# A change to a kernel

A Trainium2 kernel in raw Bass. Each change is traced through the code before it is run; then its result is given, and at the end why.

## The inputs

From the reference program:

~~~python
kernel_name = 'mk_decoder_postln_d1_seqx_r4_0f1b91'
~~~

The reference program's inputs, by name, type and shape:

~~~text
x: float32 [16, 256, 512]
ctx_2048: float32 [16, 256, 512]
L0_attn_Wq: float32 [512, 2048]
L0_attn_bq: float32 [2048]
L0_attn_Wk: float32 [512, 512]
L0_attn_bk: float32 [512]
L0_attn_Wv: float32 [512, 512]
L0_attn_bv: float32 [512]
L0_attn_Wo: float32 [2048, 512]
L0_attn_bo: float32 [512]
L0_xattn_w: float32 [512]
L0_xattn_u: float32 [512]
L0_ffn_W: float32 [512, 512]
L0_ffn_bias: float32 [512]
L0_ffn_rw1: float32 [64, 512]
L0_ffn_rb1: float32 [64]
L0_ffn_rw2: float32 [32, 64]
L0_ffn_rb2: float32 [32]
L0_ffn_A: float32 [16, 16, 512]
L0_ffn_B: float32 [16, 512, 16]
L0_ffn_gates: float32 [16]
~~~

## The kernel

This version passes the check below. Parts that the changes do not touch are left out, as marked.

~~~python
import numpy as np
import concourse.bass as bass
from concourse import mybir
from contextlib import ExitStack
BATCH, T, C = 16, 256, 512
H, HKV, HD = 16, 4, 128
P = 128
KC = C // P
TT = T // P
HALVES = 2
HEADS = H // HALVES
JL = HKV // HALVES
GROUP = H // HKV
EXP, RANK, HID = 16, 16, 64
ER = EXP * RANK // P
LW = EXP * RANK + HID
EPS = 1e-5
NEG = -1e38
MASKED = -3e38
SCALE = 1.0 / float(np.sqrt(H))
LEAD = 32.0
PAIRS = BATCH // 2
SEQ = []
for i in range(PAIRS):
    f = i % 2
    SEQ += [(f, 2 * i), (f, 2 * i + 1), (1 - f, 2 * i + 1), (1 - f, 2 * i)]
POS = len(SEQ)
ALL = POS * HEADS
FIRST_POS = {b: 4 * (b // 2) + b % 2 for b in range(BATCH)}
SECOND_POS = {b: 4 * (b // 2) + 3 - b % 2 for b in range(BATCH)}
XBUF = [(s % 4 in (1, 2)) ^ (s // 4 % 2) for s in range(POS)]
XBUF = [int(x) for x in XBUF]
def ro_buf(b):
    return b // 2 % 2 + 2 * (b % 2)
GOES_ON = [s % 4 == 1 for s in range(POS)]
READS = [sum(not GOES_ON[k] for k in range(s)) for s in range(POS)]
SWITCH = [s for s in range(1, POS) if SEQ[s][0] != SEQ[s - 1][0]]
L_S, L_T, L_PT, L_WO = 4, 5, 6, 9
L_NORM, L_SUM, L_Q, L_PV, L_OT = 5, 2, 3, 8, 9
L_ACC = HEADS - 1 + L_WO + 1
FIRST = -HEADS - 1
K_SWAP, K_SUM, K_SPLIT = 5, 7, 8
PW = 512
PK, PV, PQ, PO = 0, JL, JL + 2, JL + 2 + HEADS
NP = JL + 2 + 2 * HEADS
SPLIT_AT = [[-9, -8, -7, -6] + [h - 5 for h in range(HEADS)] + [h // 2 + 3 for h in range(HEADS)],
            [7, 8, 10, 11] + [h + 11 for h in range(HEADS)] + [h + 19 for h in range(HEADS)]]
RELOAD_AT = [-10, -9, -6, -5] + [h - 6 for h in range(HEADS)] + [h + 3 for h in range(HEADS)]
KEEP_AT = [-3, -3, -2, -2] + [h + 1 for h in range(HEADS)] + [h + 9 for h in range(HEADS)]
AHEAD = 2
TAIL_BATCH = [b for i in range(PAIRS) for b in (2 * i + 1, 2 * i)]
TAIL_AT = [t for i in range(PAIRS) for t in (32 * i + 33, 32 * i + 49)]
T_TURN, T_COPY = 2, 3
T_Y = 16
T_END = 20
LAST_SLOT = TAIL_AT[-1] + T_END
FFN_SPLIT_AT = [252 + i for i in range(2 * KC + ER)]
NF = len(FFN_SPLIT_AT)
STEPS = BATCH + 4
PARTS_AT = {250: [(0, 0)], 257: [(1, 1)], 258: [(1, 0)], 262: [(2, 0)], 263: [(2, 1)], 264: [(2, 2)]}
at = 9
for n, count in zip(range(265, 294), [1, 2, 2, 1, 1, 1, 1, 1, 1, 0, 1, 0] + [1, 1, 2, 1, 2, 1, 2, 1, 2, 1, 1, 1] + 5 * [1]):
    PARTS_AT[n] = [(at + k) // 3 for k in range(count)], [(at + k) % 3 for k in range(count)]
    PARTS_AT[n] = list(zip(*PARTS_AT[n]))
    at += count
FIRST_STEP_BEHIND = at // 3
def tail_of(n, lag):
    return TAIL_AT.index(n - lag) if n - lag in TAIL_AT else None
def head_of(n, lag):
    return n - lag if 0 <= n - lag < ALL else None
def pair_of(n, lag):
    i = n - lag
    return i // 2 if i % 2 == 0 and 0 <= i < ALL else None
def next_pos(n, m):
    s = (n - m) // HEADS + 1
    return s if (n - m) % HEADS == 0 and 0 <= s < POS else None
def extra_of(n):
    s, m = n // HEADS, n % HEADS
    kind, tile, s = {3: ("K", 0, s + 1), 5: ("K", 1, s + 1), 7: ("V", 0, s + 1), 1: ("V", 1, s)}.get(m, (None, 0, 0))
    return (kind, tile, s) if kind and 0 <= s < POS else None
UNITS = []
for n in range(FIRST, ALL):
    if n >= 0:
        UNITS.append(("Q", n, 0))
    if extra_of(n):
        UNITS.append(extra_of(n))
TURNS = []
for n in range(LAST_SLOT + 1):
    for t in range(TT):
        if tail_of(n, T_TURN + t) is not None:
            TURNS.append(("x1", tail_of(n, T_TURN + t), t))
        if tail_of(n, T_Y + t) is not None:
            TURNS.append(("y", tail_of(n, T_Y + t), t))
    for k, part in PARTS_AT.get(n, []):
        if k >= 3 and part == 0:
            TURNS.append(("w", k - 3, 0))
TURNS += [("w", f, 0) for f in range(BATCH) if ("w", f, 0) not in TURNS]
def decoder(nc, xt, xn, ctxt, wraw, bq, bk, bv, bo, wdec, ubon, wf, wl, wb, rw2,
            fbias, rb1, rb2, gates, cos_t, sin_t, mask_t, ident_t, iota_t, out):
    fp32, fr, u32 = mybir.dt.float32, mybir.dt.float32r, mybir.dt.uint32
    ALU, ACT = mybir.AluOpType, mybir.ActivationFunctionType
    ctx = ExitStack()
    with ctx:
        def sb(name, shape, dt=fp32):
            return ctx.enter_context(nc.sbuf_tensor(name, shape, dt))
        def sem(name):
            return ctx.enter_context(nc.semaphore(name))
        mixed = nc.dram_tensor("mixed", (BATCH, T, C), fp32, kind="Internal").ap()
        kept = nc.dram_tensor("kept", (HALVES, NP, P, 2 * PW), fp32, kind="Internal").ap()
        W = sb("W", [P, NP, 2, PW], fr)
        w_part = lambda piece, i: W[:, piece, i, :]
        wk_tile = lambda i, j, kc: W[:, PK + j, i, kc * HD:(kc + 1) * HD]
        wv_tile = lambda i, kc: W[:, PV + kc // 2, i, kc % 2 * JL * HD:(kc % 2 + 1) * JL * HD]
# ... lines 114 to 124 left out
        XR = sb("XR", [P, KC, T])
        X = [sb(f"X{i}", [P, 2, KC, T], fr) for i in "hl"]
        K = [sb(f"K{i}", [P, 2, JL, T], fr) for i in "hl"]
        V = [sb(f"V{i}", [P, 2, TT, JL * HD], fr) for i in "hl"]
        QB = sb("QB", [P, 2, T])
        SW = sb("SW", [P, 2, T])
        RC = sb("RC", [P, 2, 2, T])
        KB, KSW = XR[:, 0:2, :], XR[:, 2:4, :]
        KRC = sb("KRC", [P, JL, T])
        both = lambda table: table[:, :].rearrange("p (a t) -> p a t", a=1).to_broadcast([P, 2, T])
        Q = [sb(f"Q{i}", [P, 2, T], fr) for i in "hl"]
        S = sb("S", [P, 2, P + T])
        NM = sb("NM", [P, 2, TT])
        L = sb("L", [P, 2, TT])
        RL = sb("RL", [P, 2, TT])
        PT = [sb(f"PT{i}", [P, 4, P + T], fr) for i in "hl"]
        OT = [sb(f"OT{i}", [P, 2, 2, T], fr) for i in "hl"]
        RO = sb("RO", [P, 4, TT, C])
        KVT = sb("KVT", [P, 2, KC, T])
        KT, VT = KVT[:, 0, :, :], KVT[:, 1, :, :]
        stage = KVT[:, :, :, :].rearrange("p a k t -> p (a k t)").rearrange("p (s n) -> p s n", s=4)
        PS = sb("PS", [P, KC, T + 1])
        MX = PS
        QS = sb("QS", [P, KC, T + 1])
        A2 = sb("A2", [P, KC, T])
        E2 = sb("E2", [P, KC, T])
        ED = sb("ED", [P, KC, T])
        UW = sb("UW", [P, KC])
        EV = E2
        two = lambda a, h: a[:, 2 * h:2 * h + 2, :]
        ST = sb("ST", [P, 2, TT, 6])
        MV = sb("MV", [P, 2, TT, 2])
        VE = sb("VE", [P, 2, TT])
        RS = sb("RS", [P, 2, TT])
# ... lines 159 to 165 left out
        WL = (PQ + 1) * 2 * PW
# ... lines 167 to 169 left out
        FFN_FROM = [wl[:, k, :] for k in range(KC)] + [wf[:, k, :] for k in range(KC)] + [wb[:, r, :] for r in range(ER)]
        FFN_TO = [[t(i, k) for i in range(2)] for t, n in ((wl_tile, KC), (wf_tile, KC), (wd_tile, ER)) for k in range(n)]
        ffn_stage = lambda i: XR[:, i % 2 * 2:i % 2 * 2 + 2, :].rearrange("p k t -> p (k t)")[:, 0:LW if i < KC else C]
        flat = lambda a: a[:, :, :].rearrange("p a t -> p (a t)")
        XF = [RO[:, 2, :, :], RC[:, :, :, :].rearrange("p r a t -> p r (a t)")]
        X2B = [[RO[:, 0, t, :] for t in range(TT)], [flat(KRC), flat(S)[:, 256:256 + C]]]
        OUT = [tables[:, :].rearrange("p (a c) -> p a c", a=TT), XR[:, :, :].rearrange("p k t -> p (k t)").rearrange("p (a c) -> p a c", a=TT)]
        WX = QB[:, :, :]
        WT = [a[:, :, :] for a in Q]
        HST = SW[0:HID, 0, :]
        HB, HE = (SW[:, 1, a * P:(a + 1) * P].rearrange("p (a k) -> p a k", a=TT) for a in range(2))
        LOW = sb("LOW", [P, TT, EXP * RANK])
# ... lines 182 to 186 left out
        STF = sb("STF", [P, 2, TT, 6])
        MVF = sb("MVF", [P, 2, TT, 2])
        VEF = sb("VEF", [P, 2, TT])
        RSF = sb("RSF", [P, 2, TT])
        NMF = sb("NMF", [P, 2, TT])
        s_flat = S[:, :, :].rearrange("p a n -> p (a n)")
        cut = lambda at, n, k: s_flat[:, at:at + n].rearrange("p (a k) -> p a k", k=k)
        LG = cut(64, 32, EXP)
        M8, I8 = cut(96, 16, 8), cut(112, 16, 8)
        IX = cut(128, 16, 8).bitcast(u32)
        DM, EM, SE, P1, P2 = (cut(144 + 2 * k, 2, 1) for k in range(5))
        C1, C2, CF = cut(160, 32, EXP), cut(192, 32, EXP), cut(224, 32, EXP)
        bank = [ctx.enter_context(nc.psum_tensor(f"bank{i}", [P, 512], fp32)) for i in range(8)]
# ... lines 200 to 234 left out
        low_read, hid_biased, hid_exp, hid_1p, hid_inv = (sem(n) for n in ("low_read", "hid_biased", "hid_exp", "hid_1p", "hid_inv"))
        hid_read, silu_done, hid_turned, hid_copied = (sem(n) for n in ("hid_read", "silu_done", "hid_turned", "hid_copied"))
        low_done, logits_done, lg_b, lg_sum = (sem(n) for n in ("low_done", "logits_done", "lg_b", "lg_sum"))
        top_diff, top_exp, top_sum, top_p1, top_p2 = (sem(n) for n in ("top_diff", "top_exp", "top_sum", "top_p1", "top_p2"))
        coef_parts, coef_done, weighted = sem("coef_parts"), sem("coef_done"), sem("weighted")
        wt_turned, wt_hi, wt_lo, dense_done, f_mm, f_sum = (sem(n) for n in ("wt_turned", "wt_hi", "wt_lo", "dense_done", "f_mm", "f_sum"))
        f_ve, f_rs, f_rs2, f_shift, f_done = (sem(n) for n in ("f_ve", "f_rs", "f_rs2", "f_shift", "f_done"))
        f_out = [sem(f"f_out{i}") for i in range(2)]
        CONSTS = [(Bq, bq), (Bk, bk), (Bv, bv), (Cos, cos_t), (Sin, sin_t), (Mask, mask_t),
                  (Ident, ident_t), (Wb, wdec), (Ub, ubon), (Bo, bo), (Iota, iota_t),
                  (Rb2, rb2), (Gates, gates), (Rw2, rw2), (Rb1, rb1)]
        def above(eng, s, value):
            if value > 0:
                eng.wait_ge(s, value)
        def x_first(s):
            return SEQ[s][1] if 0 <= s < POS and FIRST_POS[SEQ[s][1]] == s else None
        def rows_of(n, even, odd):
            for b, lag in ((2 * (n // (4 * HEADS)), even), (2 * (n // (4 * HEADS)) + 1, odd)):
                if 0 <= b < BATCH and n == HEADS * FIRST_POS[b] + lag:
                    return b
        def x2_stored(b):
            return 16 * (b // 4 + 1)
        def piece_unused(eng, s, i):
            if i < PV:
                eng.wait_ge(k_projected, JL * s)
            elif i < PQ:
                eng.wait_ge(v_projected, TT * s)
            elif i < PO:
                eng.wait_ge(q_projected, HEADS * (s - 1) + i - PQ + 1)
            else:
                eng.wait_ge(wo_done, HEADS * (s - 1) + i - PO + 1)
        def piece_loaded(s, i):
            k = SWITCH.index(s) if s in SWITCH else None
            if s == 0:
                nc.tensor.wait_ge(w_lo, i + 1)
            elif k == 0:
                nc.tensor.wait_ge(w_lo, NP + i + 1)
            elif k is not None:
                nc.tensor.wait_ge(w_in[i], 16 * k)
        def run(eng, slot, splits=None, ffn_weights=None, step=None, ahead=0):
# ... lines 275 to 278 left out
            for n in range(FIRST, LAST_SLOT + 1):
# ... lines 280 to 285 left out
                if ffn_weights:
                    ffn_weights(n)
                for k, part in PARTS_AT.get(n, []):
                    step(k, part)
            for n in range(FIRST_STEP_BEHIND, STEPS):
                for part in range(3):
                    step(n, part)
        def stage_of(n, lag):
            return n - lag if 0 <= n - lag < BATCH else None
        block = ctx.enter_context(nc.Block())
        @block.sync
        def _(sp):
            def load_x(b):
                sp.dma_start(XR[:, :, :], xt[b, :, :, :]).then_inc(x_in, 16)
            def slot(n):
# ... lines 301 to 340 left out
                if tau is not None:
                    b = TAIL_BATCH[tau]
                    sp.wait_ge(x2_done, tau + 1)
                    sp.dma_start(mixed[b, :, :].rearrange("(a p) c -> p a c", p=P), RO[:, ro_buf(b), :, :]).then_inc(x2_out[ro_buf(b)], 16)
            def step(n, part):
                f = stage_of(n, 0)
                if f is not None and part == 0:
                    b = TAIL_BATCH[f]
                    if f >= 2:
                        sp.wait_ge(biased, f - 1)
                        sp.wait_ge(f_turned, TT * (f - 1))
                    elif f == 1:
                        sp.wait_ge(q_lo, ALL // 2)
                    else:
                        sp.wait_ge(x2_out[2], x2_stored(13))
                    sp.wait_ge(x2_out[ro_buf(b)], x2_stored(b))
                    sp.dma_start(XF[f % 2], mixed[b, :, :].rearrange("(a p) c -> p a c", p=P)).then_inc(f_in[f % 2], 16)
                f = stage_of(n, 4)
                if f is not None and part == 2:
                    sp.wait_ge(f_done, f + 1)
                    sp.dma_start(out[TAIL_BATCH[f], :, :].rearrange("(a p) c -> p a c", p=P), OUT[f % 2]).then_inc(f_out[f % 2], 16)
            def splits(hf, i):
                u = hf * NP + i
                if u >= 4:
                    sp.wait_ge(w_lo, u - 3)
                sp.dma_start(stage[:, u % 4, :], wraw[hf, i, :, :]).then_inc(stage_in[u % 4], 16)
                if u == 3:
                    for dst, src in CONSTS:
                        sp.dma_start(dst[tuple(slice(None) for _ in dst.shape)], src).then_inc(const_in, 16)
            def ffn_weights(n):
                if n == FFN_SPLIT_AT[0] - 2:
                    sp.wait_ge(k_summed, POS)
                for i in range(NF):
                    if FFN_SPLIT_AT[i] - 2 == n:
                        if i >= 2:
                            sp.wait_ge(w_lo, HALVES * NP + i - 1)
                        sp.dma_start(ffn_stage(i), FFN_FROM[i]).then_inc(f_stage_in[i % 2], 16)
                if n == FFN_SPLIT_AT[-1]:
                    sp.wait_ge(n_sum, TT * BATCH)
                    sp.dma_start(Fb[:, :], fbias).then_inc(fb_in, 16)
# ... lines 381 to 384 left out
        def _(pe):
            def three(dst, lhs, rhs, first=True, last=True):
                nc.tensor.matmul(dst, lhs[0], rhs[0], start=first, stop=False)
                nc.tensor.matmul(dst, lhs[0], rhs[1], start=False, stop=False)
                return nc.tensor.matmul(dst, lhs[1], rhs[0], start=False, stop=last)
            def proj_free(*unit):
                u = UNITS.index(unit)
                if u >= 2:
                    kind, a, s = UNITS[u - 2]
                    if kind == "Q":
                        pe.wait_ge(q_cos, a + 1)
                    elif kind == "K":
                        pe.wait_ge(k_cos, JL * s + a + 1)
                    else:
                        pe.wait_ge(v_lo, TT * s + a + 1)
            def bank_free(kind, tau, t):
                at = TURNS.index((kind, tau, t))
                if at > 0:
                    before, k, tt = TURNS[at - 1]
                    if before == "x1":
                        pe.wait_ge(kt_copied, TT * k + tt + 1)
                    elif before == "y":
                        pe.wait_ge(x2_sum, TT * k + tt + 1)
                    else:
                        pe.wait_ge(wt_lo, k + 1)
            def slot(n):
# ... lines 411 to 443 left out
                if e:
                    kind, tile, s = e
                    proj_free(*e)
                    if kind == "K":
# ... lines 448 to 453 left out
                        last.then_inc(k_projected, 1)
                    else:
                        if tile == 0:
                            piece_loaded(s, PV)
# ... lines 458 to 499 left out
            def step(n, part):
                def turn_x2(t):
                    f = stage_of(n, 1)
                    if f is not None:
                        if t == 0:
                            pe.wait_ge(f_in[f % 2], 16 * (f // 2 + 1))
                            if f == 0:
                                pe.wait_ge(q_cos, ALL)
                        above(pe, xt_lo, TT * (f - 1) + t + 1)
                        for c in range(KC):
                            last = nc.tensor.transpose(bank[t][:, c * P:(c + 1) * P], XF[f % 2][:, t, c * P:(c + 1) * P], Ident[:, :])
                        last.then_inc(f_turned, 1)
                def dense(t):
                    f = stage_of(n, 3)
                    if f is not None:
                        if f == 0 and t == 0:
                            pe.wait_ge(acc_read, READS[POS - 1] + 1)
                            pe.wait_ge(w_lo, HALVES * NP + 2 * KC)
                        above(pe, f_sum, TT * (f - 1) + t + 1)
                        for k in range(KC):
                            last = three(bank[5 + t][:, :], [x[:, f % 2, k, t * P:(t + 1) * P] for x in X],
                                         [wf_tile(i, k) for i in range(2)], k == 0, False)
                        last.then_inc(dense_done, 1)
                if part == 0:
                    f = stage_of(n, 2)
                    if f is not None:
                        if f == 0:
                            pe.wait_ge(w_lo, HALVES * NP + KC)
                            pe.wait_ge(maxed, ALL)
                            pe.wait_ge(pt_lo, ALL)
                        for t in range(TT):
                            pe.wait_ge(xt_lo, TT * f + t + 1)
                            above(pe, low_read, TT * (f - 1) + t + 1)
                            for k in range(KC):
                                last = three(bank[2 + t][:, 0:LW], [x[:, f % 2, k, t * P:(t + 1) * P] for x in X],
                                             [wl_tile(i, k) for i in range(2)], k == 0, k == KC - 1)
                            last.then_inc(low_done, 1)
                    f = stage_of(n, 3)
                    if f is not None:
                        pe.wait_ge(weighted, f + 1)
                        bank_free("w", f, 0)
                        for r in range(ER):
                            for t in range(TT):
                                last = nc.tensor.transpose(bank[7][:, r * T + t * P:r * T + (t + 1) * P], WX[:, t, r * P:(r + 1) * P], Ident[:, :])
                        last.then_inc(wt_turned, 1)
                elif part == 1:
                    dense(0)
                    turn_x2(0)
                    f = stage_of(n, 2)
                    if f is not None:
                        pe.wait_ge(silu_done, f + 1)
                        if f == 0:
                            pe.wait_ge(ot_lo, ALL // 2)
                        above(pe, lg_b, f)
                        for t in range(TT):
                            last = nc.tensor.transpose(bank[4][0:HID, t * P:(t + 1) * P], HE[:, t, :], Ident[:, :])
                        last.then_inc(hid_turned, 1)
                    dense(1)
                    turn_x2(1)
                else:
                    f = stage_of(n, 2)
                    if f is not None:
                        pe.wait_ge(hid_copied, f + 1)
                        for a in range(TT):
                            last = nc.tensor.matmul(bank[4][:, T + a * EXP:T + (a + 1) * EXP], HST[:, a * P:(a + 1) * P], Rw2, start=True, stop=True)
                        last.then_inc(logits_done, 1)
                    f = stage_of(n, 3)
                    if f is not None:
                        pe.wait_ge(wt_lo, f + 1)
                        if f == 0:
                            pe.wait_ge(w_lo, HALVES * NP + NF)
                        for t in range(TT):
                            for r in range(ER):
                                last = three(bank[5 + t][:, :], [a[:, r, t * P:(t + 1) * P] for a in WT],
                                             [wd_tile(i, r) for i in range(2)], False, r == ER - 1)
                            last.then_inc(f_mm, 1)
            run(pe, slot, step=step)
        @block.scalar
        def _(act):
            def copy(dst, src, **kw):
                return nc.scalar.activation(dst, src, ACT.Copy, **kw)
            def probabilities(n):
                g = head_of(n, L_PT)
                if g is not None:
                    act.wait_ge(turned, g + 1)
                    above(act, mixed_v, g // 2 - 1)
                    copy(PT[0][:, g % 4, :], pt_ps[:, 0:P + T]).then_inc(pt_hi, 1)
            def exponentials(n):
                g = head_of(n, L_S)
                if g is not None:
                    i = g % 2
                    act.wait_ge(maxed, g + 1)
                    for t, c in ((0, slice(0, P)), (1, slice(P, P + T))):
                        last = nc.scalar.activation(S[:, i, c], S[:, i, c], ACT.Exp, bias=NM[:, i, t:t + 1],
                                                    scale=-1.0, accum_out=L[:, i, t:t + 1])
                    last.then_inc(exped, 1)
            def normalise(n):
                g = head_of(n, L_NORM)
                if g is not None:
                    i = g % 2
                    act.wait_ge(inverted, g + 1)
                    copy(S[:, i, 0:P], S[:, i, 0:P], scale=RL[:, i, 0:1])
                    copy(S[:, i, P:P + T], S[:, i, P:P + T], scale=RL[:, i, 1:2]).then_inc(normed, 1)
            def before_rotation(n):
                g = head_of(n, 0)
                if g is not None:
                    hf, h = SEQ[g // HEADS][0], g % HEADS
                    act.wait_ge(q_projected, g + 1)
                    above(act, q_swapped, 32 * (g // 2))
                    nc.scalar.activation(QB[:, g % 2, :], proj_ps("Q", g, 0), ACT.Identity, bias=Bq[:, hf, h:h + 1]).then_inc(q_biased, 1)
            def slot(n):
                probabilities(n)
                normalise(n)
                if n % 2 == 0:
                    even(n)
                else:
                    odd(n)
                tail(n, 1)
            def even(n):
# ... lines 619 to 626 left out
                if i is not None:
                    act.wait_ge(mixed_v, i + 1)
                    above(act, wo_done, 2 * i - 2)
                    hf, j = SEQ[2 * i // HEADS][0], 2 * i % HEADS // GROUP
                    nc.scalar.activation(OT[0][:, i % 2, :, :], ot_ps[:, :, :], ACT.Identity, bias=Bv[:, hf, j:j + 1]).then_inc(ot_hi, 1)
                before_rotation(n)
            def odd(n):
# ... lines 634 to 642 left out
                if e:
                    kind, tile, s = e
                    if kind == "K":
                        act.wait_ge(k_projected, JL * s + tile + 1)
                        above(act, k_swapped, 32 * s)
                        if s == 0 and tile == 0:
                            act.wait_ge(const_in, 16 * len(CONSTS))
                        nc.scalar.activation(KB[:, tile, :], proj_ps(*e), ACT.Identity,
                                             bias=Bk[:, SEQ[s][0], tile:tile + 1]).then_inc(k_biased, 1)
                    else:
                        act.wait_ge(v_projected, TT * s + tile + 1)
                        above(act, mixed_v, HEADS // 2 * (s - 1))
# ... lines 655 to 662 left out
            def tail(n, place):
                def at(lag, p):
                    return tail_of(n, lag) if place == p else None
                def args(tau, h):
                    act.wait_ge(z_done, 2 * tau + h + 1)
                    above(act, y_turned, TT * tau)
                    nc.scalar.activation(two(A2, h), two(KT, h), ACT.Relu).then_inc(a2_arg, 1)
                def exp_e2(tau, h):
                    act.wait_ge(e2_arg, 2 * tau + h + 1)
                    nc.scalar.activation(two(E2, h), two(E2, h), ACT.Exp).then_inc(e2_done, 1)
                def exp_a2(tau, h):
                    act.wait_ge(a2_arg, 2 * tau + h + 1)
                    nc.scalar.activation(two(A2, h), two(A2, h), ACT.Exp, scale=-1.0).then_inc(a2_done, 1)
                for t in range(TT):
                    tau = at(T_COPY + t, 0)
                    if tau is not None:
                        act.wait_ge(x1_turned, TT * tau + t + 1)
                        above(act, num_done, 2 * tau)
                        if tau == 0:
                            act.wait_ge(w_lo, HALVES * NP)
                        copy(KT[:, :, t * P:(t + 1) * P], tail_ps[:, :].rearrange("p (c t) -> p c t", c=KC)).then_inc(kt_copied, 1)
                tau = at(6, 1)
                if tau is not None:
                    args(tau, 0)
                    exp_e2(tau, 0)
                tau = at(7, 1)
                if tau is not None:
                    exp_a2(tau, 0)
                    args(tau, 1)
                tau = at(8, 1)
                if tau is not None:
                    exp_e2(tau, 1)
                tau = at(9, 0)
                if tau is not None:
                    exp_a2(tau, 1)
                for h in range(2):
                    tau = at(8 + 2 * h, 1)
                    if tau is not None:
                        act.wait_ge(r_arg, 2 * tau + h + 1)
                        nc.scalar.activation(two(ED, h), two(ED, h), ACT.Exp).then_inc(r_done, 1)
            def step(n, part):
                def x_hi_tile(t):
                    f = stage_of(n, 1)
                    if f is not None:
                        above(act, dense_done, TT * (f - 2) + t + 1)
                        act.wait_ge(f_turned, TT * f + t + 1)
                        if f == 0 and t == 0:
                            act.wait_ge(q_projected, ALL)
                        copy(X[0][:, f % 2, :, t * P:(t + 1) * P], bank[t][:, :].rearrange("p (c t) -> p c t", c=KC)).then_inc(xt_hi, 1)
                if part == 0:
                    f = stage_of(n, 2)
                    if f is not None:
                        above(act, silu_done, f)
                        if f == 0:
                            act.wait_ge(q_summed, ALL // 2)
                        for t in range(TT):
                            act.wait_ge(low_done, TT * f + t + 1)
                            copy(HB[:, t, :], bank[2 + t][:, EXP * RANK:LW]).then_inc(hid_read, 1)
                        act.wait_ge(hid_biased, f + 1)
                        above(act, hid_turned, f)
                        nc.scalar.activation(HE, HB, ACT.Exp, scale=-1.0).then_inc(hid_exp, 1)
                    f = stage_of(n, 3)
                    if f is not None:
                        act.wait_ge(wt_turned, f + 1)
                        above(act, f_mm, TT * f)
                        copy(WT[0][:, :, :], bank[7][:, :].rearrange("p (r t) -> p r t", r=ER)).then_inc(wt_hi, 1)
                    f = stage_of(n, 4)
                    if f is not None:
                        act.wait_ge(f_shift, f + 1)
                        for t in range(TT):
                            last = nc.scalar.activation(OUT[f % 2][:, t, :], OUT[f % 2][:, t, :], ACT.Identity,
                                                        bias=NMF[:, f % 2, t:t + 1], scale=RSF[:, f % 2, t:t + 1])
                        last.then_inc(f_done, 1)
                elif part == 1:
                    f = stage_of(n, 2)
                    if f is not None:
                        above(act, weighted, f)
                        for t in range(TT):
                            copy(LOW[:, t, :], bank[2 + t][:, 0:EXP * RANK]).then_inc(low_read, 1)
                    x_hi_tile(0)
                    f = stage_of(n, 2)
                    if f is not None:
                        act.wait_ge(hid_turned, f + 1)
                        above(act, logits_done, f)
                        copy(HST, bank[4][0:HID, 0:T]).then_inc(hid_copied, 1)
                    x_hi_tile(1)
                else:
                    f = stage_of(n, 2)
                    if f is not None:
                        act.wait_ge(top_diff, f + 1)
                        nc.scalar.activation(EM, DM, ACT.Exp).then_inc(top_exp, 1)
            def splits(hf, i):
                u = hf * NP + i
                act.wait_ge(stage_in[u % 4], 16 * (u // 4 + 1))
                if hf == 1:
                    piece_unused(act, SWITCH[0], i)
                    act.wait_ge(w_kept[i // 2], 2 * 16)
                copy(w_part(i, 0), stage[:, u % 4, :]).then_inc(w_hi, 1)
            def ffn_weights(n):
                for i in range(NF):
                    if FFN_SPLIT_AT[i] == n:
                        act.wait_ge(f_stage_in[i % 2], 16 * (i // 2 + 1))
                        if i < KC:
                            act.wait_ge(q_projected, ALL - HEADS + 4)
                        elif i < 2 * KC:
                            act.wait_ge(q_projected, ALL - HEADS + i + 1)
                        else:
                            act.wait_ge(v_projected, TT * POS)
                        copy(FFN_TO[i][0], ffn_stage(i)).then_inc(w_hi, 1)
            run(act, slot, splits, ffn_weights, step)
        @block.gpsimd
        def _(pool):
            gp = nc.gpsimd
            def slot(n):
                if n % 2 == 0:
                    even(n)
                else:
                    odd(n)
            def even(n):
                s = next_pos(n, 2)
                if s is not None and x_first(s) is not None:
                    b = x_first(s)
                    pool.wait_ge(x_hi, b + 1)
                    gp.tensor_tensor(two(X[1][:, XBUF[s], :, :], 0), two(XR, 0), two(X[0][:, XBUF[s], :, :], 0), ALU.subtract).then_inc(x_lo, 1)
                tail(n, 0)
                s = next_pos(n, K_SPLIT)
                if s is not None:
                    pool.wait_ge(k_hi, s + 1)
                    gp.tensor_tensor(K[1][:, s % 2, :, :], KRC[:, :, :], K[0][:, s % 2, :, :], ALU.subtract).then_inc(k_lo, 1)
                i = pair_of(n, L_SUM)
                if i is not None:
                    pool.wait_ge(q_swapped, 32 * i + 32)
                    gp.tensor_tensor(SW[:, :, :], SW[:, :, :], both(Sin), ALU.mult).then_inc(q_sin, 1)
                    pool.wait_ge(q_cos, 2 * i + 2)
                    pool.wait_ge(q_sin, i + 1)
                    gp.tensor_tensor(RC[:, i % 2, :, :], RC[:, i % 2, :, :], SW[:, :, :], ALU.add).then_inc(q_summed, 1)
                tail(n, 1)
            def odd(n):
                i = pair_of(n, L_Q)
                if i is not None:
# ... lines 803 to 817 left out
            def tail(n, place):
                def at(lag, p):
                    return tail_of(n, lag) if place == p else None
                def values(tau, h):
                    pool.wait_ge(qs_done, KC * tau + 2 * h + 2)
                    pool.wait_ge(v_in, 16 * tau + 16)
                    gp.tensor_tensor(two(EV, h), two(E2, h), two(VT, h), ALU.mult).then_inc(ev_done, 1)
                def bonus(tau, h):
                    pool.wait_ge(r_done, 2 * tau + h + 1)
                    gp.tensor_tensor(two(KT, h), two(ED, h), two(VT, h), ALU.mult).then_inc(rv_done, 1)
                def numerator(tau, h):
                    pool.wait_ge(rv_done, 2 * tau + h + 1)
                    pool.wait_ge(ps_done, 2 * tau + h + 1)
                    gp.tensor_tensor(two(EV, h), two(PS, h)[:, :, 0:T], two(KT, h), ALU.add).then_inc(num_done, 1)
# ... lines 832 to 852 left out
                if tau is not None:
                    pool.wait_ge(x2_ve, tau + 1)
                    gp.tensor_tensor(RS2[:, tau % 2, :], VE2[:, tau % 2, :], Mhalf[:, :], ALU.pow).then_inc(x2_rs, 1)
            def step(n, part):
                f = stage_of(n, 4)
                if f is not None and part == 0:
                    pool.wait_ge(f_ve, f + 1)
                    above(pool, f_done, f - 1)
                    gp.tensor_tensor(RSF[:, f % 2, :], VEF[:, f % 2, :], Mhalf[:, :], ALU.pow).then_inc(f_rs, 1)
                    pool.wait_ge(f_rs, f + 1)
                    gp.tensor_tensor(NMF[:, f % 2, :], MVF[:, f % 2, :, 0], RSF[:, f % 2, :], ALU.mult).then_inc(f_rs2, 1)
                    pool.wait_ge(f_rs2, f + 1)
                    gp.tensor_scalar(NMF[:, f % 2, :], NMF[:, f % 2, :], -1.0, None, ALU.mult).then_inc(f_shift, 1)
                f = stage_of(n, 2)
                if f is not None and part == 1:
                    pool.wait_ge(f_in[f % 2], 16 * (f // 2 + 1))
                    above(pool, f_sum, TT * (f - 1))
# ... lines 870 to 876 left out
                    last.then_inc(biased, 1)
                f = stage_of(n, 2)
                if f is not None and part == 2:
                    pool.wait_ge(lg_sum, f + 1)
                    pool.wait_ge(top_p2, f + 1)
# ... lines 882 to 903 left out
        def _(dve):
            v = nc.vector
            def probabilities(n):
                g = head_of(n, L_PT)
                if g is not None:
                    dve.wait_ge(pt_hi, g + 1)
                    v.tensor_tensor(PT[1][:, g % 4, :], pt_ps[:, 0:P + T], PT[0][:, g % 4, :], ALU.subtract).then_inc(pt_lo, 1)
            def maxima(n):
                g = head_of(n, L_S)
                if g is not None:
                    i = g % 2
                    if g == 0:
                        dve.wait_ge(consts, 1)
                    dve.wait_ge(scored, g + 1)
                    above(dve, turned, g - 1)
                    for t, c in ((0, slice(0, P)), (1, slice(P, P + T))):
                        last = v.tensor_tensor_reduce(out=S[:, i, c], in0=s_ps[:, c], in1=Mask[:, c], scale=-SCALE,
                                                      scalar=3e38, op0=ALU.add, op1=ALU.min, accum_out=NM[:, i, t:t + 1])
                    last.then_inc(maxed, 1)
            def inverses(n):
                g = head_of(n, L_NORM)
                if g is not None:
                    dve.wait_ge(exped, g + 1)
                    v.reciprocal(RL[:, g % 2, :], L[:, g % 2, :]).then_inc(inverted, 1)
            def cosines(n):
                g = head_of(n, 1)
                if g is not None:
                    h = g % HEADS
                    dve.wait_ge(q_biased, g + 1)
                    above(dve, q_lo, g // 2 - 1)
                    v.scalar_tensor_tensor(out=RC[:, g // 2 % 2, g % 2, :], in0=proj_ps("Q", g, 0),
                                           scalar=Bq[:, SEQ[g // HEADS][0], h:h + 1], in1=Cos[:, :],
                                           op0=ALU.add, op1=ALU.mult).then_inc(q_cos, 1)
            def slot(n):
                inverses(n)
                cosines(n)
                if n % 2 == 0:
                    even(n)
                else:
                    odd(n)
                tail(n, 1)
            def even(n):
                e = extra_of(n - 1)
                if e:
                    kind, tile, s = e
                    if kind == "K":
                        dve.wait_ge(k_biased, JL * s + tile + 1)
                        above(dve, k_lo, s)
                        v.scalar_tensor_tensor(out=KRC[:, tile, :], in0=proj_ps(*e),
                                               scalar=Bk[:, SEQ[s][0], tile:tile + 1], in1=Cos[:, :],
                                               op0=ALU.add, op1=ALU.mult).then_inc(k_cos, 1)
                    else:
                        dve.wait_ge(v_hi, TT * s + tile + 1)
                        v.tensor_tensor(V[1][:, s % 2, tile, :], proj_ps(*e), V[0][:, s % 2, tile, :], ALU.subtract).then_inc(v_lo, 1)
# ... lines 958 to 986 left out
            def norm_stats(tiles, par, stats, mv, ve, done):
                for t in range(TT):
                    v.bn_stats(stats[:, par, t, :], tiles[:, t, :])
                dve.drain()
                for t in range(TT):
                    v.bn_aggr(mv[:, par, t, :], stats[:, par, t, :])
                dve.drain()
                v.tensor_scalar(ve[:, par, :], mv[:, par, :, 1], EPS, None, ALU.add).then_inc(done, 1)
            def norm_apply(tiles, par, mv, rs, done):
                for t in range(TT):
                    last = v.tensor_scalar(tiles[:, t, :], tiles[:, t, :], mv[:, par, t, 0:1], rs[:, par, t:t + 1],
                                           ALU.subtract, ALU.mult)
                last.then_inc(done, 1)
            def tail(n, place):
                def at(lag, p):
                    return tail_of(n, lag) if place == p else None
                def rows(tau):
                    return RO[:, ro_buf(TAIL_BATCH[tau]), :, :]
                def channels(*where):
                    return [(tail_of(n, lag), c) for c, (lag, p) in enumerate(where) if place == p and tail_of(n, lag) is not None]
# ... lines 1007 to 1055 left out
                        dve.wait_ge(r_done, 2 * tau + h + 1)
                        dve.wait_ge(qs_done, KC * tau + 2 * h + 2)
                        dve.wait_ge(ps_done, 2 * tau + h + 1)
                        v.tensor_tensor(two(A2, h), two(QS, h)[:, :, 0:T], two(ED, h), ALU.add).then_inc(den_done, 1)
                for tau, c in channels((11, 1), (13, 1), (14, 1), (15, 1)):
                    dve.wait_ge(den_done, 2 * tau + c // 2 + 1)
                    dve.wait_ge(rv_done, 2 * tau + c // 2 + 1)
                    v.reciprocal(ED[:, c, :], A2[:, c, :]).then_inc(rden_done, 1)
                for h in range(2):
                    tau = at(14 + h, h)
                    if tau is not None:
                        dve.wait_ge(num_done, 2 * tau + h + 1)
                        dve.wait_ge(rden_done, KC * tau + 2 * h + 2)
                        v.tensor_tensor(two(EV, h), two(EV, h), two(ED, h), ALU.mult).then_inc(y_done, 1)
                for t in range(TT):
                    tau = at(T_Y + 1 + t, 0)
                    if tau is not None:
                        dve.wait_ge(y_turned, TT * tau + t + 1)
                        v.tensor_tensor(rows(tau)[:, t, :], tail_ps[:, :], rows(tau)[:, t, :], ALU.add).then_inc(x2_sum, 1)
                tau = at(T_END - 2, 1)
                if tau is not None:
                    dve.wait_ge(x2_sum, TT * tau + TT)
                    norm_stats(rows(tau), tau % 2, ST2, MV2, VE2, x2_ve)
                tau = at(T_END - 1, 1)
                if tau is not None:
                    dve.wait_ge(x2_rs, tau + 1)
                    norm_apply(rows(tau), tau % 2, MV2, RS2, x2_done)
            def step(n, part):
                def x_lo_tile(t):
                    f = stage_of(n, 1)
                    if f is not None:
                        dve.wait_ge(xt_hi, TT * f + t + 1)
                        v.tensor_tensor(X[1][:, f % 2, :, t * P:(t + 1) * P], bank[t][:, :].rearrange("p (c t) -> p c t", c=KC),
                                        X[0][:, f % 2, :, t * P:(t + 1) * P], ALU.subtract).then_inc(xt_lo, 1)
                def out_sum(lag, t):
                    f = stage_of(n, lag)
                    if f is not None:
                        dve.wait_ge(f_mm, TT * f + t + 1)
                        if t == 0:
                            dve.wait_ge(biased, f + 1)
                            above(dve, f_out[f % 2], 16 * (f // 2))
                        v.tensor_tensor(OUT[f % 2][:, t, :], bank[5 + t][:, :], X2B[f % 2][t], ALU.add).then_inc(f_sum, 1)
                if part == 0:
                    out_sum(4, 1)
                    f = stage_of(n, 4)
                    if f is not None:
                        dve.wait_ge(f_sum, TT * f + TT)
                        above(dve, f_shift, f - 1)
                        norm_stats(OUT[f % 2], f % 2, STF, MVF, VEF, f_ve)
                    f = stage_of(n, 2)
                    if f is not None:
                        dve.wait_ge(hid_read, TT * f + TT)
                        v.tensor_tensor(HB, HB, per_row(Rb1, HID), ALU.add).then_inc(hid_biased, 1)
                elif part == 1:
                    f = stage_of(n, 2)
                    if f is not None:
                        dve.wait_ge(hid_exp, f + 1)
                        v.tensor_scalar(HE, HE, 1.0, None, ALU.add).then_inc(hid_1p, 1)
                        dve.wait_ge(hid_1p, f + 1)
                        v.reciprocal(HE, HE).then_inc(hid_inv, 1)
                        dve.wait_ge(hid_inv, f + 1)
                        v.tensor_tensor(HE, HB, HE, ALU.mult).then_inc(silu_done, 1)
                    f = stage_of(n, 3)
                    if f is not None:
                        dve.wait_ge(wt_hi, f + 1)
                        v.tensor_tensor(WT[1][:, :, :], bank[7][:, :].rearrange("p (r t) -> p r t", r=ER), WT[0][:, :, :], ALU.subtract).then_inc(wt_lo, 1)
                    x_lo_tile(0)
                    x_lo_tile(1)
                else:
                    f = stage_of(n, 2)
                    if f is not None:
                        dve.wait_ge(logits_done, f + 1)
                        above(dve, coef_parts, f)
                        lgp = bank[4][:, T:T + TT * EXP].rearrange("p (a e) -> p a e", e=EXP)
                        v.tensor_tensor(LG, lgp, per_row(Rb2, EXP), ALU.add).then_inc(lg_b, 1)
                        dve.drain()
                        for t in range(TT):
                            v.max(M8[:, t, :], LG[:, t, :])
                        dve.drain()
                        v.tensor_tensor(DM, M8[:, :, 1:2], M8[:, :, 0:1], ALU.subtract).then_inc(top_diff, 1)
                        for t in range(TT):
                            v.max_index(IX[:, t, :], M8[:, t, :], LG[:, t, :])
                        dve.drain()
                        v.tensor_copy(I8, IX).then_inc(lg_sum, 1)
                        dve.wait_ge(top_exp, f + 1)
                        v.tensor_scalar(SE, EM, 1.0, None, ALU.add).then_inc(top_sum, 1)
                        dve.wait_ge(top_sum, f + 1)
                        v.reciprocal(P1, SE).then_inc(top_p1, 1)
                        dve.wait_ge(top_p1, f + 1)
                        v.tensor_tensor(P2, EM, P1, ALU.mult).then_inc(top_p2, 1)
                        dve.wait_ge(top_p2, f + 1)
                        dve.wait_ge(lg_sum, f + 1)
                    out_sum(3, 0)
            def splits(hf, i):
                u = hf * NP + i
                dve.wait_ge(w_hi, u + 1)
                v.tensor_tensor(w_part(i, 1), stage[:, u % 4, :], w_part(i, 0), ALU.subtract).then_inc(w_lo, 1)
            def ffn_weights(n):
                for i in range(NF):
                    if FFN_SPLIT_AT[i] == n:
                        dve.wait_ge(w_hi, HALVES * NP + i + 1)
                        v.tensor_tensor(FFN_TO[i][1], ffn_stage(i), FFN_TO[i][0], ALU.subtract).then_inc(w_lo, 1)
            run(dve, slot, splits, ffn_weights, step)
def layouts(i):
    g = lambda n: np.asarray(i[n])
    x, ctx = g("x"), g("ctx_2048")
    order = np.concatenate([np.arange(0, HD, 2), np.arange(1, HD, 2)])
    heads = np.array([[g_ * HKV + hf * JL + jl for jl in range(JL) for g_ in range(GROUP)] for hf in range(HALVES)])
    wq = g("L0_attn_Wq").reshape(KC, P, H, HD)[:, :, heads][..., order]
    wk = g("L0_attn_Wk").reshape(KC, P, HALVES, JL, HD)[..., order]
    wv = g("L0_attn_Wv").reshape(KC, P, HALVES, JL * HD)
    wo = g("L0_attn_Wo").reshape(H, HD, C)[heads]
    e = EXP
    row = lambda a: np.broadcast_to(a, (P, a.shape[0]))
    return dict(
        xt=x.reshape(BATCH, T, KC, P).transpose(0, 3, 2, 1), xn=x,
        ctxt=ctx.reshape(BATCH, T, KC, P).transpose(0, 3, 2, 1),
        wraw=np.concatenate([
            wk.transpose(2, 3, 1, 0, 4).reshape(HALVES, JL, P, PW),
            wv.transpose(2, 0, 1, 3).reshape(HALVES, 2, 2, P, JL * HD).transpose(0, 1, 3, 2, 4).reshape(HALVES, 2, P, PW),
            wq.transpose(2, 3, 1, 0, 4).reshape(HALVES, HEADS, P, PW),
            wo], axis=1),
# ... lines 1178 to 1188 left out
def tables():
    theta = np.float32(1.0) / np.float32(10000.0) ** (np.arange(0, HD, 2, dtype=np.float32) / np.float32(HD))
    angle = (np.arange(T, dtype=np.float32)[None, :] * theta[:, None]).astype(np.float32)
    c, s = (f(angle.astype(np.float64)).astype(np.float32) for f in (np.cos, np.sin))
    tri = np.where(np.arange(P)[None, :] <= np.arange(P)[:, None], 0.0, MASKED).astype(np.float32)
    return dict(cos_t=np.concatenate([c, c]), sin_t=np.concatenate([-s, s]),
                mask_t=np.concatenate([tri, np.zeros((P, P), np.float32), tri], axis=1),
                ident_t=np.eye(P, dtype=np.float32),
                iota_t=np.broadcast_to(np.arange(EXP, dtype=np.float32), (P, EXP)))
def kernel(**inputs):
    import concourse.bacc as bacc
    from concourse.bass_utils import run_bass_kernel_spmd as run
    nc = bacc.Bacc("TRN2", target_bir_lowering=False, num_devices=1)
    arrays, args = {}, {}
    for name, a in (layouts(inputs) | tables()).items():
        arrays[f"in_{name}"] = a = np.ascontiguousarray(a)
        args[name] = nc.dram_tensor(f"in_{name}", a.shape, mybir.dt.from_np(a.dtype), kind="ExternalInput").ap()
    args["out"] = nc.dram_tensor("out_x", (BATCH, T, C), mybir.dt.float32, kind="ExternalOutput").ap()
    decoder(nc, **args)
    return run(nc, [arrays], core_ids=[0]).results[0]["out_x"]
~~~

## The check

Each version is built for the chip and then run in the instruction-level simulator with its race detector on. The run must end, and the outputs must be finite and agree with the reference within bounds. A version can fail by a data race, a semaphore race, a deadlock, NaN or inf, wrong values, a read of memory that it has not written, or a refusal by the build. The simulator fills memory that was never written with NaN and refuses most reads of bytes that still belong to an earlier tile.

## Change 1, to the kernel above

~~~diff
--- before.py
+++ after.py
@@ -57,7 +57,7 @@
 FFN_SPLIT_AT = [252 + i for i in range(2 * KC + ER)]
 NF = len(FFN_SPLIT_AT)
 STEPS = BATCH + 4
-PARTS_AT = {250: [(0, 0)], 257: [(1, 1)], 258: [(1, 0)], 262: [(2, 0)], 263: [(2, 1)], 264: [(2, 2)]}
+PARTS_AT = {250: [(0, 0)], 257: [(1, 1)], 258: [(1, 2), (1, 0)], 262: [(2, 0)], 263: [(2, 1)], 264: [(2, 2)]}
 at = 9
 for n, count in zip(range(265, 294), [1, 2, 2, 1, 1, 1, 1, 1, 1, 0, 1, 0] + [1, 1, 2, 1, 2, 1, 2, 1, 2, 1, 1, 1] + 5 * [1]):
     PARTS_AT[n] = [(at + k) // 3 for k in range(count)], [(at + k) % 3 for k in range(count)]
@@ -554,9 +554,9 @@
                         for t in range(TT):
                             last = nc.tensor.transpose(bank[4][0:HID, t * P:(t + 1) * P], HE[:, t, :], Ident[:, :])
                         last.then_inc(hid_turned, 1)
+                else:
                     dense(1)
                     turn_x2(1)
-                else:
                     f = stage_of(n, 2)
                     if f is not None:
                         pe.wait_ge(hid_copied, f + 1)
@@ -726,6 +726,18 @@
                         act.wait_ge(wt_turned, f + 1)
                         above(act, f_mm, TT * f)
                         copy(WT[0][:, :, :], bank[7][:, :].rearrange("p (r t) -> p r t", r=ER)).then_inc(wt_hi, 1)
+                elif part == 1:
+                    f = stage_of(n, 2)
+                    if f is not None:
+                        above(act, weighted, f)
+                        for t in range(TT):
+                            copy(LOW[:, t, :], bank[2 + t][:, 0:EXP * RANK]).then_inc(low_read, 1)
+                    x_hi_tile(0)
+                    f = stage_of(n, 2)
+                    if f is not None:
+                        act.wait_ge(hid_turned, f + 1)
+                        above(act, logits_done, f)
+                        copy(HST, bank[4][0:HID, 0:T]).then_inc(hid_copied, 1)
                     f = stage_of(n, 4)
                     if f is not None:
                         act.wait_ge(f_shift, f + 1)
@@ -733,20 +745,8 @@
                             last = nc.scalar.activation(OUT[f % 2][:, t, :], OUT[f % 2][:, t, :], ACT.Identity,
                                                         bias=NMF[:, f % 2, t:t + 1], scale=RSF[:, f % 2, t:t + 1])
                         last.then_inc(f_done, 1)
-                elif part == 1:
-                    f = stage_of(n, 2)
-                    if f is not None:
-                        above(act, weighted, f)
-                        for t in range(TT):
-                            copy(LOW[:, t, :], bank[2 + t][:, 0:EXP * RANK]).then_inc(low_read, 1)
-                    x_hi_tile(0)
-                    f = stage_of(n, 2)
-                    if f is not None:
-                        act.wait_ge(hid_turned, f + 1)
-                        above(act, logits_done, f)
-                        copy(HST, bank[4][0:HID, 0:T]).then_inc(hid_copied, 1)
+                else:
                     x_hi_tile(1)
-                else:
                     f = stage_of(n, 2)
                     if f is not None:
                         act.wait_ge(top_diff, f + 1)
@@ -1106,9 +1106,6 @@
                     if f is not None:
                         dve.wait_ge(hid_read, TT * f + TT)
                         v.tensor_tensor(HB, HB, per_row(Rb1, HID), ALU.add).then_inc(hid_biased, 1)
-                elif part == 1:
-                    f = stage_of(n, 2)
-                    if f is not None:
                         dve.wait_ge(hid_exp, f + 1)
                         v.tensor_scalar(HE, HE, 1.0, None, ALU.add).then_inc(hid_1p, 1)
                         dve.wait_ge(hid_1p, f + 1)
@@ -1119,9 +1116,10 @@
                     if f is not None:
                         dve.wait_ge(wt_hi, f + 1)
                         v.tensor_tensor(WT[1][:, :, :], bank[7][:, :].rearrange("p (r t) -> p r t", r=ER), WT[0][:, :, :], ALU.subtract).then_inc(wt_lo, 1)
+                elif part == 1:
                     x_lo_tile(0)
+                else:
                     x_lo_tile(1)
-                else:
                     f = stage_of(n, 2)
                     if f is not None:
                         dve.wait_ge(logits_done, f + 1)
~~~

### Trace

1. The hunks.
   - `PARTS_AT`: slot 258 gains `(1, 2)` ahead of `(1, 0)`.
   - PE: `dense(1)`, `turn_x2(1)` move from part 1 to part 2 (banks 6 and 1; `dense_done`, `f_turned`).
   - ACT: the lag-4 OUT activation (`f_done`) moves from part 0 to the end of part 1; `x_hi_tile(1)` goes to part 2.
   - DVE: the SiLU chain (`hid_1p`, `hid_inv`, `silu_done`) and `wt_lo` move into part 0; `x_lo_tile(1)` goes to part 2.

2. Schedule. Is any part lost? Step 1 has lag-1 stage f=0, so tile 1 of batch 0 now needs part (1,2), which slot 258 supplies. There the lag-2, -3 and -4 stages are None. `at` still starts at 9; the counts sum to 33, so it ends at 42 and `FIRST_STEP_BEHIND` = 14. Steps 14 to 19 run all parts. `TURNS` takes only k>=3, so it is unchanged. Nothing is dropped.

3. First trip, tile 1. PE at (1,1) waits `f_in[0]` 16 and `q_cos` ALL, then turns bank 0; at (1,2) it turns bank 1 behind those waits on its queue. ACT `x_hi_tile(1)` waits `f_turned` 2, DVE waits `xt_hi` 2 and raises `xt_lo` to 2. Step (2,0) at 262 waits `xt_lo` 2, produced at 258. SP's f=2 load waits `f_turned` 2, also from 258.

4. Does the split of X tiles overwrite a tile in use? At step n=10, PE part 1 does `dense(0)` for f=7, and part 2 does `dense(1)`, then `turn_x2(1)` for f=9. ACT's tile 1 write into X[.., 1, ..] waits `dense_done` 2*7+2=16, which is that `dense(1)`. The earlier low matmuls of f=7 precede it on PE, whose matmuls complete in program order by the Trainium skill's TensorE page. DVE writes X[1] after `xt_hi`. Bank 1 reuse waits `xt_lo` 2*8+2=18 from step 9. These accesses stay ordered.

5. Can `dense(1)` stall? It waits `f_sum` 2*6+2=14, from `out_sum(4, 1)` in DVE part 0 of the same step, before any tile work. That waits `f_mm` 14 from PE part 2 of step 9. No cycle.

6. SiLU in part 0. DVE raises `hid_biased`, then waits `hid_exp`; ACT part 0 reads both low tiles, waits `hid_biased`, and makes HE. HE's new write waits `hid_turned` f. DVE's three HE operations keep their semaphore waits. PE part 1 waits `silu_done`; ACT part 1 then waits `hid_turned`; PE part 2 waits `hid_copied`. The chain runs forward.

7. `wt_lo` in part 0: does DVE block on something it issues later? `wt_hi` needs `wt_turned`, which needs `weighted` (pool part 2, previous step) and `bank_free("w", f, 0)`. The danger is a y turn in the same slot, whose `x2_sum` DVE issues one slot later. Part 0 for k>=3 falls at 265, 267, 269, 272, 277, 279, 281, 283, 285, 288, 291. The last y turns are at 273, 274, 289, 290; x1 turns at 259, 260, 275, 276. Before 291 comes y at 290, with `x2_sum` in DVE's slot 291, ahead of that slot's steps. Before 277 comes x1 at 276, with `kt_copied` in ACT's slot 277, again ahead of its steps. The 273 and 289 y turns need `wt_lo` from 272 and 288, now already issued. No cycle at any of these.

8. OUT and `f_done`. Pool part 0 raises `f_shift` from `f_ve`; ACT part 1 waits `f_shift` f+1. Pool's next RSF and NMF overwrite waits `f_done` f-1, and SP stores in part 2 after `f_done`. DVE's `out_sum(3, 0)` in the same step writes the other parity. For f=15 all this runs in step 19. `f_out` still gates reuse of a buffer.

9. Bank 7 and bank 4. DVE reads bank 7 after `wt_hi`, so it does not meet ACT's read; the next turn waits `wt_lo` or later. In bank 4, logits wait `hid_copied`, and the next transposes wait `lg_b` f. The skill's PSUM bank-collision warning is met by these waits.

10. Semaphores. Each moved increment keeps its engine and its 0-then-1 tile order, so count meanings hold. No operand is new in form. The body of `run` and parts of slot code are left out, so their order is taken from the printed loop.

11. Weighing: the riskiest access is DVE's blocking read of bank 7 in part 0; its wait `wt_hi` closes through turns freed no later than the same slot's earlier code. No fault remains, so a pass is forecast.

Verdict before the run: it passes the check (chance of passing: 88 in 100).

### Result

The version passed the check.

## Why change 1 passed

A near version deadlocked:

~~~text
DeadlockException: Deadlock detected!
simulate(): machine quiescent with 47 timeline(s) still parked — deadlock:
  core 0 I-13279: parked on SemWait { wait: SyncWait { sync_type: semaphore, id: 216, ant_name: Some("xt_lo"), wait_mode: sem_ge_imm, wait_value: Some(2), wait_reg: None }, receive_overhead_ns: 29 }
  core 0 I-13297: p
~~~

From that version to this one:

~~~diff
--- before.py
+++ after.py
@@ -58,5 +58,5 @@
 NF = len(FFN_SPLIT_AT)
 STEPS = BATCH + 4
-PARTS_AT = {250: [(0, 0)], 257: [(1, 1)], 258: [(1, 0)], 262: [(2, 0)], 263: [(2, 1)], 264: [(2, 2)]}
+PARTS_AT = {250: [(0, 0)], 257: [(1, 1)], 258: [(1, 2), (1, 0)], 262: [(2, 0)], 263: [(2, 1)], 264: [(2, 2)]}
 at = 9
 for n, count in zip(range(265, 294), [1, 2, 2, 1, 1, 1, 1, 1, 1, 0, 1, 0] + [1, 1, 2, 1, 2, 1, 2, 1, 2, 1, 1, 1] + 5 * [1]):
~~~

The change moves tile 1's work (`turn_x2(1)`, `x_hi_tile(1)`, `x_lo_tile(1)`) from part 1 to part 2. In the steady steps all three parts run, so it is only re-timed. The fill is different: slots 250 to 264 are listed by hand, and step 1 had only `(1, 1)` and `(1, 0)`. Step 1 is where `stage_of(n, 1)` gives f = 0, so tile 1 of f = 0 is turned only if part 2 of step 1 runs.

The line that keeps it right is `258: [(1, 2), (1, 0)]`. There PE raises `f_turned` to 2, ACT raises `xt_hi` to 2 and DVE raises `xt_lo` to 2. At slot 262, PE's part 0 of step 2 loops over t with `pe.wait_ge(xt_lo, TT * f + t + 1)`, which for f = 0, t = 1 asks for 2.

The near version differs in that entry alone. Without `(1, 2)`, tile 1 of f = 0 is never turned, `xt_lo` stops at 1, and the message shows an instruction parked on `xt_lo` with value 2. That it is PE's wait at `(2, 0)` is likely; the message prints no engine. The deciding rule comes from the code: a wait needs its increment issued.

On a chip. No chip run of this version is shown, and a pass in the simulator leaves that open.

The trace in hindsight. The forecast was right. Steps 2 and 3 decided it: `(1,2)` supplies tile 1, and `xt_lo` reaches 2 before slot 262.

Step 4 holds at "waits `dense_done` 2*7+2=16": for f = 9, `above(act, dense_done, TT * (f - 2) + t + 1)` gives 2*7+1+1 = 16, and its "Bank 1 reuse waits `xt_lo` 2*8+2=18" also holds. Recounted, no number in it is wrong. Step 2 is false at "tile 1 of batch 0": the tile is that of f = 0, and `TAIL_BATCH[0]` is batch 1; the need for `(1, 2)` is the same.

The part lists of step 7 and the count sum of 33 recount correctly. Order inside a slot rests on the partly left-out `run`, as step 10 says. The pass settles the deadlock doubts of steps 5 to 7 in the simulator.

To carry over. When work moves between parts of a software pipeline whose first steps are listed by hand, check that each fill step still runs every part that now holds work for its live stages, and follow the first wait on that work's semaphore.
